# First layer norm: inverse deviation moved from the Pool queue to interleaved Vector instructions, with the node pipeline shifted earlier

A Trainium2 kernel in raw Bass, reviewed for correctness before it was run.

## The reference

~~~python
import numpy as np
import jax
import jax.numpy as jnp
def _softmax(x, axis=-1):
    return jax.nn.softmax(x, axis=axis)
def _gelu(x):
    return jax.nn.gelu(x, approximate=True)
def _silu(x):
    return jax.nn.silu(x)
def _sigmoid(x):
    return jax.nn.sigmoid(x)
def _layernorm(x, axis=-1, eps=1e-05):
    m = jnp.mean(x, axis=axis, keepdims=True)
    v = jnp.var(x, axis=axis, keepdims=True)
    return (x - m) / jnp.sqrt(v + eps)
def _scatter_add(tgt, idx, src, axis=0):
    return tgt.at[idx].add(src)
def _segment_sum(src, seg, n):
    return jax.ops.segment_sum(src, seg, n)
kernel_name = 'mk_gnn_resnorm_d2_gnn_r8_ed14ac'
def setup_inputs(seed: int=0):
    np.random.seed(seed)
    _w = jnp.asarray
    def _rec_inputs():
        import jax
        import jax.numpy as jnp
        _gk = jax.random.key(seed)
        x = -0.0003713 + 1 * jax.random.normal(jax.random.fold_in(_gk, 1), (6250, 256), jnp.float32)
        _s = jax.random.randint(jax.random.fold_in(_gk, 2), (50000,), 0, 6250, jnp.int32)
        _d = jax.random.randint(jax.random.fold_in(_gk, 3), (50000,), 0, 6250, jnp.int32)
        _loop = jnp.arange(6250, dtype=jnp.int32)
        src = jnp.concatenate([_s, _d, _loop])
        dst = jnp.concatenate([_d, _s, _loop])
        _o = jnp.argsort(dst, stable=True)
        src = src[_o]
        dst = dst[_o]
        edge_type_8 = jax.random.randint(jax.random.fold_in(_gk, 12), (106250,), 0, 8, jnp.int32)
        return (x, src, dst, edge_type_8)
    x, src, dst, edge_type_8 = _rec_inputs()
    def _L0_gnn_setup():
        import jax, jax.numpy as jnp
        import numpy as np
        N_NODES = 6250
        N_EDGES = 100000
        D_IN = 256
        D_OUT = 256
        key = jax.random.key(seed)
        k1, k2, k3, k4 = jax.random.split(key, 4)
        bound = 1.0 / np.sqrt(D_IN)
        vertex_features = jax.random.normal(k1, (N_NODES, D_IN), dtype=jnp.float32)
        edge_index = jax.random.randint(k2, (2, N_EDGES), 0, N_NODES, dtype=jnp.int32)
        w0 = jax.random.uniform(k3, (D_IN, D_OUT), minval=-bound, maxval=bound, dtype=jnp.float32)
        w1 = jax.random.uniform(k4, (D_IN, D_OUT), minval=-bound, maxval=bound, dtype=jnp.float32)
        return {'vertex_features': vertex_features, 'edge_index': edge_index, 'w0': w0, 'w1': w1}
    _L0_gnn_all = _L0_gnn_setup()
    _L0_gnn_in = {k: v for k, v in _L0_gnn_all.items() if k in ('w0', 'w1')}
    del _L0_gnn_all
    def _L1_gnn_setup():
        import jax, jax.numpy as jnp
        import numpy as np
        N, E, R, H, D = (3750, 37500, 8, 8, 32)
        IN_F = 256
        NEG_SLOPE = 0.2
        key = jax.random.key(seed)
        k = jax.random.split(key, 6)
        x = jax.random.normal(k[0], (N, IN_F), dtype=jnp.float32)
        W = jax.random.normal(k[1], (R, H * D, IN_F), dtype=jnp.float32) * 0.05
        attn_src = jax.random.normal(k[2], (H, D), dtype=jnp.float32) * 0.1
        attn_dst = jax.random.normal(k[3], (H, D), dtype=jnp.float32) * 0.1
        edge_index = jax.random.randint(k[4], (2, E), 0, N, dtype=jnp.int64) if jax.config.read('jax_enable_x64') else jax.random.randint(k[4], (2, E), 0, N, dtype=jnp.int32)
        edge_type = jax.random.randint(k[5], (E,), 0, R, dtype=edge_index.dtype)
        return dict(x=x, W=W, attn_src=attn_src, attn_dst=attn_dst, edge_index=edge_index, edge_type=edge_type)
    _L1_gnn_all = _L1_gnn_setup()
    _L1_gnn_in = {k: v for k, v in _L1_gnn_all.items() if k in ('W', 'attn_src', 'attn_dst')}
    del _L1_gnn_all
    return {'x': x, 'src': src, 'dst': dst, 'edge_type_8': edge_type_8, 'L0_gnn_w0': _L0_gnn_in['w0'], 'L0_gnn_w1': _L0_gnn_in['w1'], 'L1_gnn_W': _L1_gnn_in['W'], 'L1_gnn_attn_src': _L1_gnn_in['attn_src'], 'L1_gnn_attn_dst': _L1_gnn_in['attn_dst']}
def reference(x, src, dst, edge_type_8, L0_gnn_w0, L0_gnn_w1, L1_gnn_W, L1_gnn_attn_src, L1_gnn_attn_dst):
    import jax
    import jax.numpy as jnp
    def _L0_gnn_ref(vertex_features, edge_index, w0, w1):
        import jax, jax.numpy as jnp
        import numpy as np
        N_NODES = 6250
        N_EDGES = 100000
        D_IN = 256
        D_OUT = 256
        w0_features = vertex_features @ w0
        w1_features = vertex_features @ w1
        dst, src = (edge_index[0], edge_index[1])
        messages = w1_features[src]
        neighbours = jax.ops.segment_sum(messages, dst, num_segments=vertex_features.shape[0])
        return jax.nn.relu(w0_features + neighbours)
    def _L1_gnn_ref(x, W, attn_src, attn_dst, edge_index, edge_type):
        import jax, jax.numpy as jnp
        import numpy as np
        N, E, R, H, D = (3750, 37500, 8, 8, 32)
        IN_F = 256
        NEG_SLOPE = 0.2
        n = x.shape[0]
        r = W.shape[0]
        h, d = attn_src.shape
        h_all = jnp.einsum('nf,rof->rno', x, W).reshape(r, n, h, d)
        src, dst = (edge_index[0], edge_index[1])
        h_src = h_all[edge_type, src]
        h_dst = h_all[edge_type, dst]
        scores = jnp.einsum('ehd,hd->eh', h_src, attn_src) + jnp.einsum('ehd,hd->eh', h_dst, attn_dst)
        scores = jnp.where(scores > 0, scores, NEG_SLOPE * scores)
        amax = jnp.maximum(jax.ops.segment_max(scores, dst, num_segments=n), 0.0)
        w = jnp.exp(scores - amax[dst])
        denom = jax.ops.segment_sum(w, dst, num_segments=n) + 1e-12
        w = w / denom[dst]
        msg = h_src * w[..., None]
        out = jax.ops.segment_sum(msg, dst, num_segments=n)
        return out.reshape(n, h * d)
    edge_index = jnp.stack([src, dst])
    x = _layernorm(x + _L0_gnn_ref(x, edge_index, L0_gnn_w0, L0_gnn_w1), axis=-1)
    x = _layernorm(x + _L1_gnn_ref(x, L1_gnn_W, L1_gnn_attn_src, L1_gnn_attn_dst, edge_index, edge_type_8), axis=-1)
    return x
_drawn_inputs = setup_inputs
def setup_inputs(seed=0):
    import zlib
    import numpy as np
    out = dict(_drawn_inputs(seed))
    spreads = {}
    factors = {}
    for name, (base, spread) in spreads.items():
        noise = np.random.default_rng([zlib.crc32(name.encode()), seed]).standard_normal(out[name].shape)
        drawn = base * np.exp(spread * noise) if base else spread * noise
        out[name] = jnp.asarray(drawn.astype(out[name].dtype))
    for name, factor in factors.items():
        out[name] = (out[name] * factor).astype(out[name].dtype)
    return out
~~~

## The kernel before

This version passed the check below.

Parts that the change does not touch are left out, as marked.

~~~python
from contextlib import ExitStack
import concourse.bass as bass
from concourse import mybir
P = 128
F32 = mybir.dt.float32
BF16 = mybir.dt.bfloat16
F16 = mybir.dt.float16
I32 = mybir.dt.int32
ALU = mybir.AluOpType
ACT = mybir.ActivationFunctionType
X = mybir.AxisListType.X
BIG = 1.0e30
NO_NODE = 8191.0
LN_EPS = 1e-5
DEN_EPS = 1e-12
SLOPE = 0.2
def graph_layers(nc, x, xT, src, dst, etype, w0, w1, W, WT, attn_src, attn_dst, out):
    N, D = x.shape
    E = src.shape[0]
    R = W.shape[0]
    H, HD = attn_src.shape
    DC = D // P
    NT = -(-N // P) + 1
    NT += NT % 2
    NP_ = NT * P
    ET = -(-E // P)
    TAIL = E - (ET - 1) * P
    B = P // H
    NB = -(-(ET + NT - 2) // B)
    STEPS = B * NB
    BLK = -(-STEPS // P)
    KP = BLK * P
    FULL = (ET - 1) // P
    REST = (ET - 1) - FULL * P
    RH = R * H
    AW = D + H
    KW = 2 * P + 2
    SLOTS = B + 1
    assert D == H * HD and B * H == P
    BK = NT // 2
    SPAN = 2 * P
    KR = BLK * P
    FULLR = E // KR
    PP = 4
    TB = PP * BLK
    NBT = -(-(-(-E // KR)) // PP)
    HC = P // 2
    WW = (TB * P + BK * (2 * HC - 2)) // HC
    COLS = -(-((E + BK * (P - 1)) // P) // 8) * 8
    NG = COLS // 4
    RING = 5
    SEL = 3
    OH = COLS // 2
    MASKED = 18
    EARLY = BK - MASKED
    WIDE_AT, WAB_AT = 20, 28
    assert WW <= P and COLS <= KR and OH <= 512 and E <= P * KR and NP_ * 512 < 2 ** 24
    def dram(name, shape, dt):
        return nc.dram_tensor(name, shape, dt, kind="Internal").ap()
# ... lines 60 to 70 left out
    with ExitStack() as ctx:
        def sb(name, shape, dt):
            return ctx.enter_context(nc.sbuf_tensor(name, shape, dt))
        def sem(name):
            return ctx.enter_context(nc.semaphore(name))
        nodes = sb("nodes", [P, NT * AW], F32)
        RW = 25600
        region = sb("region", [P, RW], F32)
        ZW = 4864 + NT * RH
# ... lines 80 to 95 left out
        ps = ctx.enter_context(nc.psum_tensor("ps", [P, 8, 512], F32))
# ... lines 97 to 106 left out
        GA = 13312
# ... lines 108 to 200 left out
        tmp4 = misc[:, 112:116]
        four_i = misc[:, 128:256].bitcast(I32)
        pt_i = misc[:, 256:257].bitcast(I32)
        blk = misc[:, 264:264 + DC * 2 * H].rearrange("p (c n) -> p c n", c=DC)
        goes_f = misc[:, 192:192 + 8 * PP]
        goes_i = misc[:, 224:224 + 8 * PP].bitcast(I32)
        col_i = misc[:, 296:296 + 8 * PP].bitcast(I32)
        odd_i = misc[:, 328:328 + 8 * PP].bitcast(I32)
        goes_col = misc[:, 360:360 + 8 * PP]
        sides = misc[:, 128:128 + 16 * PP].rearrange("p (s k) -> p s k", s=2)
# ... lines 211 to 217 left out
        sel0 = [view(region, o + 4 * SPAN * n, 4, SPAN) for n in range(SEL)]; o += 4 * SPAN * SEL
        assert o <= RW
        o = 2 * COLS
        xts = [view(edge_z, o + 2 * DC * P * h, 2, DC, P) for h in range(2)]; o += 4 * DC * P
        xn = [view(edge_z, o + 2 * D * h, 2, D) for h in range(2)]; o += 4 * D
        tmp = [view(edge_z, o + 2 * D * h, 2, D) for h in range(2)]; o += 4 * D
        assert o <= 4864
        b_sb = view(edge_z, 4864, NT * RH)
        stats = [sb(f"stats{h}", [P, 6], F32) for h in range(2)]
        moments = [sb(f"moments{h}", [P, 2, 2], F32) for h in range(2)]
        veps = [sb(f"veps{h}", [P, 2], F32) for h in range(2)]
        rstd = [sb(f"rstd{h}", [P, 2], F32) for h in range(2)]
        acc = view(nodes, 0, NT * AW)
        o = 0
        rows = [view(region, o + B * AW * s, B, AW) for s in range(4)]; o += 4 * B * AW
        sel = [view(region, o + 4 * P * q, 4, P) for q in range(4)]; o += 16 * P
        apart = [view(region, o + 4 * P * h, 4, P) for h in range(2)]; o += 8 * P
        near_b = [view(region, o + B * P // 2 * h, B * P // 2).bitcast(BF16) for h in range(2)]; o += B * P
        st = [view(region, o + 4 * P * q, 4, P) for q in range(4)]; o += 16 * P
        prod = view(region, o, 8, H, R); o += 8 * RH
        bsel = [view(region, o + P * h, B, H) for h in range(2)]; o += 2 * P
        tmask = [view(region, o + B * R * h, B, R) for h in range(2)]; o += 2 * B * R
        z_c = [view(region, o + P * h, B, H) for h in range(2)]; o += 2 * P
        assert o <= RW
        o = 0
# ... lines 243 to 303 left out
        block = ctx.enter_context(nc.Block())
        ds = bass.ds
        ITN = NT // 2
        assert NT % 2 == 0
        SU = {}
        PS = {"counts": 1, "v": 2, "wide": 2, "wab": 7, "q": 8, "bucket": 9}
        IN = {"v": 2, "wide": 6, "wab": 7, "q": 9, "w_f": 10, "bucket": 12, "cells": 12}
# ... lines 311 to 316 left out
        def is_batch(b):
            return not isinstance(b, int) or 0 <= b < NB
        def in_batches(body):
            for i in range(-2, NB + 2):
                body(i)
        def on_scalar(k):
            return k % 4 == 0
        def window_ready(eng, k):
            if on_scalar(k):
                eng.wait_ge(win_a, k // 4 + 1)
            else:
                eng.wait_ge(win_v, k - k // 4)
        AT = {"pads": 0, "rows": 3, "firsts": 4, "tiles": 5, "gather": 19, "local": 22, "turn": 22, "edges": 26,
              "borders": 31, "whole": 36, "links": 43}
        USED = (E + BK * (P - 1)) // P
        NU = 10 * (BK - 1) + 6
        def done_at(t):
            return -(-(min(t + 1, BK - 1) * USED // (BK - 1)) // 4) - 1
        def turn_at(t):
            return done_at(t) + (9 if t < BK - 1 else 13)
        LATE = 25
        assert all(done_at(t) < NG for t in range(BK)) and done_at(BK - 2) == NG - 1
        def unit_at(t, k):
            return done_at(t) + (10 if t < BK - 1 else 19) + 9 * k // 10
        def units_of(t):
            return [(h, q) for h in range(2) for q in range(5) if t < BK - 1 or h == 0 or q == 4]
        @block.vector
        def _(v):
            n = [0]
            def do(ins):
                n[0] += 1
                ins.then_inc(setup, 1)
                v.wait_ge(setup, n[0])
            v.memset(src_i, NT * P).then_inc(pads_set, 1)
            v.memset(dst_i, 0).then_inc(pads_set, 1)
            v.memset(minus_half[:, :], -0.5).then_inc(pads_set, 1)
            v.wait_ge(iotas, 2)
            do(v.tensor_copy(iota_c, it_i[:, 0:COLS]))
# ... lines 355 to 357 left out
            do(v.tensor_copy(iota8[:, :], it_i[:, 0:R]))
            do(v.tensor_scalar(four_i, it_i[:, 0:P], PP // 2, PP // 2, ALU.logical_shift_right, ALU.logical_shift_left))
            SU["iotas"] = n[0]
            do(v.tensor_scalar(ident[:, :], iota_row[:, :], part[:, 0:1], None, ALU.is_equal))
            do(v.memset(ones[:, :], 1.0))
            do(v.tensor_scalar(earlier, iota_row[:, :], part[:, 0:1], None, ALU.is_gt))
            do(v.tensor_copy(batch_first, four_i))
            do(v.tensor_scalar(batch_past, batch_first, float(PP), part[:, 0:1], ALU.add, ALU.is_gt))
            do(v.tensor_scalar(batch_first, batch_first, part[:, 0:1], None, ALU.is_gt))
            for b in range(BLK):
                last = v.tensor_scalar(kf[:, b:b + 1], part[:, 0:1], float(P * b), None, ALU.add)
            do(last)
            v.wait_ge(edges_in, 16 * 6)
            do(v.tensor_scalar(loc_i, src_i, 8, None, ALU.logical_shift_right))
            v.tensor_copy(bt, loc_i).then_inc(bt_made, 1)
            v.wait_ge(bt_made, 1)
# ... lines 374 to 451 left out
            do(v.tensor_scalar(sides[:, 0, :], sides[:, 1, :], -1.0, 1.0, ALU.mult, ALU.add))
            v.tensor_scalar(part_i, v_col, 11, 4, ALU.logical_shift_right, ALU.logical_shift_left).then_inc(split_made, 1)
            v.tensor_scalar(v_col, v_col, 2047, None, ALU.bitwise_and).then_inc(split_made, 1)
            v.wait_ge(split_made, 2)
            v.tensor_copy(v_high, part_i).then_inc(split_made, 1)
            v.tensor_scalar(v_low, v_col, 2.0 ** -7, None, ALU.mult).then_inc(split_made, 1)
            v.wait_ge(sort_in, IN["q"])
            v.tensor_scalar(w_i, q_i, 6, None, ALU.logical_shift_right).then_inc(wp_made, 1)
            v.tensor_scalar(p_i, q_i, HC - 1, None, ALU.bitwise_and).then_inc(wp_made, 1)
            v.wait_ge(wp_made, 2)
# ... lines 462 to 517 left out
            for h in range(2):
                v.wait_ge(sort_in, IN["cells"] + h + 1)
                v.tensor_scalar(y_idx[:, h * OH:(h + 1) * OH], cells_i[:, h * OH:(h + 1) * OH], 9, None,
                                ALU.logical_shift_right).then_inc(y_ready, 1)
            v.wait_ge(y_ready, 2)
            do(v.tensor_scalar(cells_i, cells_i, 511, None, ALU.bitwise_and))
# ... lines 524 to 575 left out
            def borders():
# ... lines 577 to 584 left out
                do(v.tensor_copy(pi[:, 0:1], part[:, 0:1]))
                do(v.tensor_scalar(pi[:, 1:2], pi[:, 0:1], 3, None, ALU.logical_shift_right))
                do(v.tensor_scalar(pi[:, 0:1], pi[:, 0:1], H - 1, None, ALU.bitwise_and))
                do(v.tensor_copy(pj[:, 0:2], pi))
                do(v.scalar_tensor_tensor(out=pj[:, 2:3], in0=pj[:, 0:1], scalar=float(SLOTS), in1=pj[:, 1:2],
                                          op0=ALU.mult, op1=ALU.add))
                for h in range(H):
                    last = v.tensor_scalar(pick[:, h * SLOTS:(h + 1) * SLOTS], iota_row[:, 0:SLOTS], float(h * SLOTS),
                                           pj[:, 2:3], ALU.add, ALU.is_equal)
                do(last)
            def whole_steps():
                v.wait_ge(firsts_io, 16 * 3)
                do(v.tensor_tensor(kl_rows[:, :, P + 1], kl_rows[:, :, KW - 1], kl_rows[:, :, P], ALU.mult))
                SU["kl"] = n[0]
            def link_rows():
                NBX = KP // B
                v.wait_ge(links_io, 16 * 4)
                v.memset(links_x, 0.0).then_inc(links_made, 1)
                v.wait_ge(links_made, 1)
                v.tensor_copy(links_x[0:NBX, 0, :, 1:SLOTS],
                              links_c[0:NBX, 0, :].unsqueeze(1).to_broadcast([NBX, H, B])).then_inc(links_made, 1)
                v.tensor_copy(links_x[0:NBX, 1, :, 0:B],
                              links_c[0:NBX, 1, :].unsqueeze(1).to_broadcast([NBX, H, B])).then_inc(links_made, 1)
            bucket_regs = [v.alloc_register(f"bucket{k}") for k in range(16)]
            v.wait_ge(sort_in, IN["bucket"])
            v.wait_ge(y_done, NT)
            def add_columns(g, bucket):
                for u in range(4):
                    k = 4 * g + u
                    v.wait_ge(segs0, k + 1)
                    if k:
                        v.wait_ge(added0, k)
                    into = sums0[:, ds(bucket[u] * (2 * D), 2 * D)]
                    v.tensor_tensor(into, ps[:, u, :], into, ALU.add).then_inc(added0, 1)
            def node_sums(t, at_bucket):
                par = t % 2
                x1 = tmp[par]
                v.wait_ge(xt_in[par], 16 * (t // 2 + 1 + (ITN + 1 - par) // 2))
                v.wait_ge(added0, 4 * done_at(t) + 4)
                if t >= 2:
                    v.wait_ge(xn_made, 2 * t - 2)
                v.scalar_tensor_tensor(out=x1, in0=sums0[:, ds(at_bucket * (2 * D), 2 * D)].rearrange("p (t n) -> p t n", t=2),
                                       scalar=0.0, in1=x_two[par], op0=ALU.max, op1=ALU.add).then_inc(relu_made, 1)
                v.wait_ge(relu_made, t + 1)
                for h in range(2):
                    v.bn_stats(stats[h][:, :], x1[:, h, :]).then_inc(stats_made, 1)
                for h in range(2):
                    v.wait_ge(stats_made, 2 * t + h + 1)
                    v.sem_inc(stats_seen, 1)
                    v.bn_aggr(moments[par][:, h, :], stats[h][:, :]).then_inc(aggr_made, 1)
                v.wait_ge(aggr_made, 2 * t + 2)
                v.tensor_scalar(veps[par][:, :], moments[par][:, :, 1], LN_EPS, None, ALU.add).then_inc(veps_made, 1)
            def normalise(t):
                par = t % 2
                v.wait_ge(rstd_made, t + 1)
                if t >= 2:
                    v.wait_ge(xt_ps, t - 1)
                    v.wait_ge(x1_kept[par], 16 * (t // 2))
                for h in range(2):
                    v.tensor_scalar(xn[par][:, h, :], tmp[par][:, h, :], moments[par][:, h, 0:1],
                                    rstd[par][:, h:h + 1], ALU.subtract, ALU.mult).then_inc(xn_made, 1)
            pad_rows()
            v.wait_ge(jobs_made, 1)
            job_regs = [v.alloc_register(f"sum_job{k}") for k in range(BK - 1)]
            v.load(job_regs, job_row[0:1, 0:BK - 1])
            jobs = [v.snap(r, min_val=0, max_val=BK - 2) for r in job_regs] + [BK - 1]
            for g in range(NG + LATE):
                if g < NG:
                    if g % 4 == 0:
                        some = min(16, COLS - 4 * g)
                        v.load(bucket_regs[0:some], bucket_row[0:1, 4 * g:4 * g + some])
                        bucket = [v.snap(r, min_val=0, max_val=BK - 1) for r in bucket_regs[0:some]]
                    add_columns(g, bucket[4 * (g % 4):4 * (g % 4) + 4])
                if g == AT["rows"]:
                    edge_rows()
                if g == AT["tiles"]:
                    step_tiles()
                if AT["tiles"] < g <= AT["tiles"] + BLK:
                    step_tiles_of(g - AT["tiles"] - 1)
                if g == AT["local"]:
                    step_places()
                if AT["turn"] < g <= AT["turn"] + 2 * BLK and (g - AT["turn"]) % 2 == 0:
                    turned_places((g - AT["turn"]) // 2 - 1)
                if g == AT["edges"]:
                    edge_features()
                if g == AT["borders"]:
                    borders()
                if g == AT["whole"]:
                    whole_steps()
                if g == AT["links"]:
                    link_rows()
                for t in range(BK):
                    if g == done_at(t) + 1:
                        node_sums(t, jobs[t])
                    if g == done_at(t) + 8:
                        normalise(t)
            v.memset(acc, 0.0).then_inc(acc_zero, 1)
            v.wait_ge(h_stored, 16 * (NT - 1))
            for h in range(2):
                v.wait_ge(x1_kept[h], 16 * ((ITN + 1 - h) // 2))
            v.memset(back, 0.0)
            v.memset(lev, 0.0).then_inc(begun, 1)
            v.wait_ge(begun, 1)
            v.wait_ge(acc_zero, 1)
            v.sem_inc(peaked, 2)
            v.sem_inc(added, 4)
            v.sem_inc(carry_kept, 1)
            v.sem_inc(sum_made, 2)
            def mask(b):
                v.tensor_tensor(tmask[b % 2], type_t[:, ds(B * b, B)].unsqueeze(2).to_broadcast([P, B, R]),
                                iota8[:, :].unsqueeze(1).to_broadcast([P, B, R]), ALU.is_equal).then_inc(mask_made, 1)
            def select(b, half):
                v.wait_ge(mask_made, b + 1)
                v.wait_ge(b_made, 4 * b + 2 * half + 2)
                if b + half:
                    v.wait_ge(bsel_made, 2 * b + half)
                v.tensor_tensor(prod, ps[:, 5 + half, :].rearrange("p (u h r) -> p u h r", u=8, h=H),
                                tmask[b % 2][:, 8 * half:8 * half + 8, :].unsqueeze(2).to_broadcast([P, 8, H, R]),
                                ALU.mult).then_inc(prod_made, 1)
            def selected(b, half):
                v.wait_ge(prod_made, 2 * b + half + 1)
                v.tensor_reduce(bsel[b % 2][:, 8 * half:8 * half + 8, :], prod, X, ALU.add).then_inc(bsel_made, 1)
            scores = ps[:, 7, 0:P]
            levels = ps[:, 7, 2 * P:4 * P].rearrange("p (a k h) -> p a h k", a=2, h=H)
# ... lines 709 to 736 left out
            tile_regs = [v.alloc_register(f"sum_tile{k}") for k in range(B)]
            def tiles_of(b, half):
                regs = tile_regs[8 * half:8 * half + 8]
                v.load(regs, tile_row[0:1, ds(B * b + 8 * half, 8)])
# ... lines 741 to 863 left out
            def mean_values(it):
                if it >= 8 and it % 2 == 0:
                    v.wait_ge(x2_ps, it // 2 - 3)
                elif it >= 8:
                    v.wait_ge(fin_made, 2 * it - 14)
                v.tensor_tensor(res[it % 8].rearrange("p t (h d) -> p t h d", h=H),
# ... lines 870 to 874 left out
                v.wait_ge(x1_in[it % 8], 16 * (it // 8 + 1))
                v.tensor_tensor(res[it % 8], res[it % 8], x1_back[it % 8], ALU.add).then_inc(sum_made, 1)
            def residual_stats(it):
                par = it % 2
                if par:
                    v.wait_ge(sum_made, it // 2 + 3)
                else:
                    v.wait_ge(x2_ps, it // 2 + 1)
                v.wait_ge(aggr_made, 2 * (ITN + it))
                for h in range(2):
                    v.bn_stats(stats[h][:, :], res[it % 8][:, h, :] if par else ps[:, it // 2 % 4, h * D:(h + 1) * D]).then_inc(stats_made, 1)
                if it >= 4:
                    v.wait_ge(rstd_made, ITN + 4 * (it - 4) + 4)
                for h in range(2):
                    v.wait_ge(stats_made, 2 * (ITN + it) + h + 1)
                    v.sem_inc(stats_seen, 1)
                    v.bn_aggr(moments_at[it % 4][:, h, :], stats[h][:, :]).then_inc(aggr_made, 1)
            mean_values(0)
            mean_values(1)
            for it in range(ITN):
                if it + 2 < ITN:
                    mean_values(it + 2)
                if it + 1 < ITN and it % 2 == 0:
                    add_first(it + 1)
                residual_stats(it)
        @block.sync
        def _(sp):
# ... lines 902 to 986 left out
            def load_nodes(t):
# ... lines 988 to 990 left out
                if t < BK - 1:
                    sp.dma_start(x_two[par], x[ds(jobs[t] * (2 * P), 2 * P), :]
                                 .rearrange("(t p) n -> p t n", p=P)).then_inc(xt_in[par], 16)
                else:
                    sp.dma_start(x_two[par][0:N - 2 * t * P, 0, :], x[2 * t * P:N, :]).then_inc(xt_in[par], 16)
            def keep_nodes(t):
                par = t % 2
                sp.wait_ge(xn_made, 2 * t + 2)
                sp.dma_start(x1_d[ds(jobs[t] * (2 * P), 2 * P), :].rearrange("(t p) n -> p t n", p=P),
                             xn[par]).then_inc(x1_kept[par], 16)
            assert BK == ITN and (2 * ITN - 1) * P > N - P and N <= (2 * ITN - 1) * P
            for c in range(NG + LATE):
                if c == AT["rows"]:
# ... lines 1004 to 1007 left out
                    last_edges()
                if c == AT["borders"]:
                    first_steps()
                if c == AT["whole"]:
                    store_links()
                if AT["whole"] < c <= AT["whole"] + 2 * H and (c - AT["whole"]) % 2 == 0:
                    store_kl((c - AT["whole"]) // 2 - 1)
                if c == AT["links"]:
                    store_levels()
                for t in range(BK):
                    if c == max(0, done_at(t) - 8):
                        load_nodes(t)
                    if c == done_at(t) + 8:
                        keep_nodes(t)
            sp.wait_ge(kl_kept, 16 * H)
            sp.wait_ge(near_kept, 16)
            sp.wait_ge(links_io, 16 * 5)
            sp.wait_ge(begun, 1)
            def load_places(b, par):
                sp.dma_start(near_b[par], near_d[ds(B * P * b, B * P)].partition_broadcast(P)).then_inc(near_in[par], 16)
            def load_steps(b, par):
                sp.wait_ge(peaked, b + 1)
                sp.dma_start(kl[par], kl_d[ds(P * b, P), :]).then_inc(kl_in[par], 16)
                sp.dma_start(links[par].rearrange("p a n -> p (a n)"),
                             level_d[ds(b, 1), :].rearrange("a n -> (a n)").partition_broadcast(P)).then_inc(links_in[par], 16)
            def load_ahead(b, par, turns):
                load_steps(b, par)
# ... lines 1035 to 1041 left out
            def load_x1(it):
                if 2 <= it < 8:
                    sp.wait_ge(b_made, 4 * NB)
                elif it >= 8 and it % 2 == 0:
                    sp.wait_ge(x2_ps, it // 2 - 3)
                elif it >= 8:
                    sp.wait_ge(sum_made, it // 2 - 1)
                sp.dma_start(x1_back[it % 8], x1_d[ds(2 * it * P, 2 * P), :]
                             .rearrange("(t p) n -> p t n", p=P)).then_inc(x1_in[it % 8], 16)
            def store_out(it):
                for h in range(2):
                    sp.wait_ge(fin_made, 2 * it + h + 1)
                    sp.dma_start(out[ds((2 * it + h) * P, P), :], fin[2 * (it % 4) + h]).then_inc(stored[it % 4], 16)
            for it in range(7):
                load_x1(it)
            for it in range(7, ITN):
                load_x1(it)
                store_out(it - 7)
            for it in range(ITN - 7, ITN - 1):
                store_out(it)
            sp.wait_ge(fin_made, NT - 1)
            sp.dma_start(out[(NT - 2) * P:N, :], fin[2 * ((ITN - 1) % 4)][0:N - (NT - 2) * P, :]).then_inc(stored[(ITN - 1) % 4], 16)
            for n in range(4):
                sp.wait_ge(stored[n], 32 * ((ITN + 2 - n) // 4) + (16 if n == (ITN - 1) % 4 else 0))
        @block.gpsimd
        def _(g):
# ... lines 1068 to 1071 left out
            def gather_columns(c):
                if c >= RING:
                    g.wait_ge(segs0, 4 * (c - RING) + 4)
                for u in range(4):
                    k = 4 * c + u
                    g.indirect_dma_start(rows0[c % RING][:, u, :], None, y_d,
                                         bass.IndirectOffsetOnAxis(ap=y_idx[:, k:k + 1], axis=0),
                                         bounds_check=node_bound, oob_is_err=True).then_inc(gath0[c % RING], 16)
            def gather_step_rows():
                g.wait_ge(setup, SU["tiles"])
                g.wait_ge(rows_stored, 16)
                for b in range(BLK):
                    g.indirect_dma_start(step_f[:, b, :], None, edge_rows_d,
                                         bass.IndirectOffsetOnAxis(ap=i_i[:, b:b + 1], axis=0),
                                         bounds_check=KP - 1, oob_is_err=True).then_inc(step_rows, 16)
            for h in range(2):
                g.wait_ge(y_stored[h], 16 * ((ITN + 1 - h) // 2))
            g.wait_ge(y_ready, 1)
            def inverse_deviation(t):
                par = t % 2
                g.wait_ge(veps_made, t + 1)
                if t >= 2:
                    g.wait_ge(xn_made, 2 * t - 2)
                g.tensor_tensor(rstd[par][:, :], veps[par][:, :], minus_half[:, :], ALU.pow).then_inc(rstd_made, 1)
            for c in range(NG + LATE):
                if c < NG:
                    if 4 * c <= OH < 4 * c + 4:
                        g.wait_ge(y_ready, 2)
                    gather_columns(c)
                if c == AT["gather"]:
                    gather_step_rows()
                for t in range(BK):
                    if c == done_at(t) + 7:
                        inverse_deviation(t)
            g.wait_ge(h_stored, 16 * (NT - 1))
            ha_rows = ha_d.rearrange("n (r w) -> (n r) w", w=AW)
            def gather(b, s):
                for q in range(4):
                    g.wait_ge(segs, B * b + 4 * q + 4)
                    g.sem_inc(pool_turns, 1)
                    for u in range(4):
                        k = 4 * q + u
                        g.indirect_dma_start(rows[s][:, k, :], None, ha_rows,
                                             bass.IndirectOffsetOnAxis(ap=idx_t[:, B * b + k:B * b + k + 1], axis=0),
                                             bounds_check=row_bound, oob_is_err=True).then_inc(gath[s][q], 16)
            g.wait_ge(begun, 1)
            for b in range(NB):
                gather(b, b % 4)
            def finish(it):
                n = it % 4
                g.wait_ge(aggr_made, 2 * (ITN + it) + 2)
                if it >= 4:
                    g.wait_ge(fin_made, 2 * it - 6)
                g.tensor_scalar(veps_at[n], moments_at[n][:, :, 1], LN_EPS, None, ALU.add).then_inc(rstd_made, 1)
                g.tensor_scalar(minus_mean[n], moments_at[n][:, :, 0], -1.0, None, ALU.mult).then_inc(rstd_made, 1)
                g.wait_ge(rstd_made, ITN + 4 * it + 1)
                g.tensor_tensor(rstd_at[n], veps_at[n], minus_half[:, :], ALU.pow).then_inc(rstd_made, 1)
                g.wait_ge(rstd_made, ITN + 4 * it + 3)
                g.tensor_tensor(shift[n], minus_mean[n], rstd_at[n], ALU.mult).then_inc(rstd_made, 1)
            for it in range(ITN):
                finish(it)
        @block.scalar
        def _(a):
            def by_blocks(row):
                return row.rearrange("p (t b) -> p b t", b=BLK)
            def keep_products(tile):
                par, h = tile // 2 % 2, tile % 2
                a.wait_ge(y_ps, tile + 1)
                if tile >= 4 and h == 0:
                    a.wait_ge(y_stored[par], 16 * ((tile // 2 - 2) // 2 + 1))
                a.copy(y_two[par][:, h, :], ps[:, tile % 2, 0:D]).then_inc(y_kept, 1)
                a.copy(sums0[:, tile * D:(tile + 1) * D], ps[:, tile % 2, D:2 * D]).then_inc(y_done, 1)
            keep_products(0)
            a.wait_ge(setup, SU["iotas"])
# ... lines 1146 to 1160 left out
            for tile in range(EARLY, NT):
# ... lines 1162 to 1167 left out
                if tile == WAB_AT:
                    a.wait_ge(sort_ps, PS["wab"])
                    wps = ps[:, 6, 0:DC * 2 * RH].rearrange("p (c r a h) -> p c r a h", c=DC, r=R, a=2)
                    for c in range(DC):
                        a.copy(wab[:, c, 0:RH].rearrange("p (r h) -> p r h", r=R), wps[:, c, :, 0, :])
                        last = a.copy(wab[:, c, RH:2 * RH].rearrange("p (h r) -> p r h", r=R), wps[:, c, :, 1, :])
                    last.then_inc(sort_in, 1)
            a.copy(grid_p, iota_row[:, 0:HC].unsqueeze(2).to_broadcast([P, HC, 2])).then_inc(grids_made, 1)
            a.copy(grid_w, iota_row[:, 0:WW].unsqueeze(2).to_broadcast([P, WW, 2])).then_inc(grids_made, 1)
# ... lines 1177 to 1183 left out
            def windows_of(k):
# ... lines 1185 to 1187 left out
                for j in range(TB):
                    last = a.activation(to[:, j, :], iota_row[:, 0:WW], ACT.Abs, bias=w_f[:, TB * k + j:TB * k + j + 1],
                                        scale=-1.0)
                last.then_inc(s_near, 1)
                a.wait_ge(s_near, BK - MASKED + k // 4 + 1 + max(k - 2, 0))
                a.activation(to, to, ACT.Relu, bias=ones[:, 0:1], scale=-1.0).then_inc(win_a, 1)
# ... lines 1194 to 1201 left out
            for k in range(NBT):
# ... lines 1203 to 1205 left out
                if k == 2:
                    a.wait_ge(sort_ps, PS["bucket"])
                    a.copy(bucket_row[0:1, 0:512], ps[0:1, 0, :]).then_inc(sort_in, 1)
                    a.copy(bucket_row[0:1, 512:KR], ps[0:1, 1, 0:KR - 512]).then_inc(sort_in, 1)
# ... lines 1210 to 1213 left out
            def column_one_hots(c):
                if c >= SEL:
                    a.wait_ge(segs0, 4 * (c - SEL) + 4)
                for u in range(4):
                    last = a.activation(sel0[c % SEL][:, u, :], iota_n[:, :], ACT.Abs,
                                        bias=y_local[:, 4 * c + u:4 * c + u + 1], scale=-1.0)
                last.then_inc(sel0_near, 1)
                a.wait_ge(sel0_near, c + 1)
                a.activation(sel0[c % SEL].rearrange("p u n -> p (u n)"), sel0[c % SEL].rearrange("p u n -> p (u n)"), ACT.Relu,
# ... lines 1223 to 1232 left out
            LONE = 2 * min(t for t in range(BK) if unit_at(t, 0) >= NG) - 1
# ... lines 1234 to 1236 left out
            def copy_unit(t, n, h, q):
# ... lines 1238 to 1241 left out
                if q < 4:
                    if q == 0 and tile <= LONE:
                        a.wait_ge(h_stored, 16 * tile)
                    elif q == 0:
                        a.wait_ge(segs0, COLS)
                    a.copy(own[:, 2 * q:2 * q + 2, 0:D],
                           ps[:, bank, :].rearrange("p (r n) -> p r n", r=2)).then_inc(unit_copied, 1)
# ... lines 1249 to 1257 left out
                else:
                    a.copy(b_sb[:, ds(jobs[t] * (2 * RH) + h * RH, RH)], ps[:, bank, RH:2 * RH]).then_inc(unit_copied, 1)
            unit = 0
            for c in range(NG + LATE + 1):
# ... lines 1262 to 1283 left out
            def distances(b, q):
                for u in range(4):
                    last = a.activation(apart[q % 2][:, u, :], iota_row[:, :], ACT.Abs,
                                        bias=local_t[:, ds(B * b + 4 * q + u, 1)], scale=-1.0)
                last.then_inc(aparts, 1)
            def one_hots(b, q):
                a.wait_ge(aparts, 4 * b + q + 1)
# ... lines 1291 to 1313 left out
                if ahead:
                    node_one_hots(i + 2, 2)
                if summing:
                    one_hots(i - 1, 3)
                if c:
                    a.wait_ge(drop_made, 2 * i + 2)
                    a.activation(factor, drop, ACT.Exp).then_inc(factors, 1)
                    a.wait_ge(shifted, i + 1)
                    a.activation(e_row, s_row[h], ACT.Exp).then_inc(exps, 1)
            in_batches(batch)
            def normalise(it):
                par = it % 2
                a.wait_ge(rstd_made, ITN + 4 * it + 4)
                if it >= 4:
                    a.wait_ge(stored[it % 4], 32 * (it // 4))
                for h in range(2):
                    a.activation(fin[2 * (it % 4) + h], res[it % 8][:, h, :] if par else ps[:, it // 2 % 4, h * D:(h + 1) * D],
                                 ACT.Identity, bias=shift[it % 4][:, h:h + 1], scale=rstd_at[it % 4][:, h:h + 1]).then_inc(fin_made, 1)
            for it in range(ITN):
                normalise(it)
        @block.tensor
        def _(t):
            def turn_rows(row, bank):
                for b in range(BLK):
                    mm = t.transpose(ps[:, bank + b // 4, (b % 4) * P:(b % 4) * P + P], row[:, b * P:b * P + P], ident[:, :])
                return mm
            t.wait_ge(w_in, 32)
            def products(tile):
# ... lines 1342 to 1407 left out
            for k in range(NBT):
                move(k)
                if k == 1:
                    t.wait_ge(setup, SU["bucket"])
                    t.wait_ge(y_done, NT)
                    for b in range(BLK):
# ... lines 1414 to 1418 left out
            settle(NBT - 1)
            t.wait_ge(sort_in, IN["bucket"])
            def sum_columns(c):
                t.wait_ge(gath0[c % RING], 64 * (c // RING + 1))
                t.wait_ge(sel0_made, c + 1)
                for u in range(4):
                    if c:
                        t.wait_ge(added0, 4 * (c - 1) + u + 1)
                    for h in range(2):
                        mm = t.matmul(ps[:, u, h * D:(h + 1) * D], lhsT=sel0[c % SEL][:, u, h * P:(h + 1) * P],
                                      rhs=rows0[c % RING][:, u, :], start=True, stop=True)
                    mm.then_inc(segs0, 1)
            def first_edges():
                t.wait_ge(setup, SU["firsts"])
# ... lines 1433 to 1444 left out
            def turn_nodes(job):
                par = job % 2
                t.wait_ge(xn_made, 2 * job + 2)
                if job:
                    t.wait_ge(xts_made, job)
# ... lines 1450 to 1486 left out
            t.wait_ge(steps_stored, 32)
            t.wait_ge(added0, COLS)
            t.wait_ge(unit_copied, NU)
            t.wait_ge(begun, 1)
            t.sem_inc(segs, 64)
            tile_regs = [t.alloc_register(f"score_tile{k}") for k in range(B)]
            def tiles_of(b, half):
                regs = tile_regs[8 * half:8 * half + 8]
                t.load(regs, tile_row[0:1, ds(B * b + 8 * half, 8)])
# ... lines 1496 to 1572 left out
def kernel(x, src, dst, edge_type_8, L0_gnn_w0, L0_gnn_w1, L1_gnn_W, L1_gnn_attn_src, L1_gnn_attn_dst):
# ... lines 1574 to 1587 left out
    aps = {k: nc.dram_tensor(k + "_in", a.shape, mybir.dt.from_np(a.dtype), kind="ExternalInput").ap()
           for k, a in arrays.items()}
    out = nc.dram_tensor("out", (n, d), F32, kind="ExternalOutput").ap()
# ... lines 1591 to 1594 left out
~~~

## The change

The first layer norm's 1/sqrt(var + eps) was one `pow` on GpSimd, queued among that engine's indirect gathers. The change computes it on the Vector engine with the bit-shift estimate and three Newton steps. These are split into eleven small instructions and slotted between the column additions, so that their waits overlap useful work. With the result ready sooner, normalise, store, transpose and projection of each node pair all move three groups earlier.

~~~diff
--- before.py
+++ after.py
@@ -226,8 +226,9 @@
         stats = [sb(f"stats{h}", [P, 6], F32) for h in range(2)]
         moments = [sb(f"moments{h}", [P, 2, 2], F32) for h in range(2)]
         veps = [sb(f"veps{h}", [P, 2], F32) for h in range(2)]
         rstd = [sb(f"rstd{h}", [P, 2], F32) for h in range(2)]
+        curve = [sb(f"curve{h}", [P, 2], F32) for h in range(2)]
         acc = view(nodes, 0, NT * AW)
         o = 0
         rows = [view(region, o + B * AW * s, B, AW) for s in range(4)]; o += 4 * B * AW
         sel = [view(region, o + 4 * P * q, 4, P) for q in range(4)]; o += 16 * P
@@ -332,13 +333,16 @@
         NU = 10 * (BK - 1) + 6
         def done_at(t):
             return -(-(min(t + 1, BK - 1) * USED // (BK - 1)) // 4) - 1
         def turn_at(t):
-            return done_at(t) + (9 if t < BK - 1 else 13)
+            return done_at(t) + (6 if t < BK - 1 else 10)
         LATE = 25
+        INVERSE = 11
+        def inverse_at(t, step):
+            return done_at(t) + 2 + step // 4, step % 4
         assert all(done_at(t) < NG for t in range(BK)) and done_at(BK - 2) == NG - 1
         def unit_at(t, k):
-            return done_at(t) + (10 if t < BK - 1 else 19) + 9 * k // 10
+            return done_at(t) + (7 if t < BK - 1 else 16) + 9 * k // 10
         def units_of(t):
             return [(h, q) for h in range(2) for q in range(5) if t < BK - 1 or h == 0 or q == 4]
         @block.vector
         def _(v):
@@ -607,16 +611,34 @@
                               links_c[0:NBX, 1, :].unsqueeze(1).to_broadcast([NBX, H, B])).then_inc(links_made, 1)
             bucket_regs = [v.alloc_register(f"bucket{k}") for k in range(16)]
             v.wait_ge(sort_in, IN["bucket"])
             v.wait_ge(y_done, NT)
-            def add_columns(g, bucket):
-                for u in range(4):
-                    k = 4 * g + u
-                    v.wait_ge(segs0, k + 1)
-                    if k:
-                        v.wait_ge(added0, k)
-                    into = sums0[:, ds(bucket[u] * (2 * D), 2 * D)]
-                    v.tensor_tensor(into, ps[:, u, :], into, ALU.add).then_inc(added0, 1)
+            def add_column(k, bucket):
+                v.wait_ge(segs0, k + 1)
+                if k:
+                    v.wait_ge(added0, k)
+                into = sums0[:, ds(bucket * (2 * D), 2 * D)]
+                v.tensor_tensor(into, ps[:, k % 4, :], into, ALU.add).then_inc(added0, 1)
+            def inverse_deviation(t, step):
+                par = t % 2
+                root, half = rstd[par][:, :], curve[par][:, :]
+                if step:
+                    v.wait_ge(rstd_made, INVERSE * t + step)
+                else:
+                    v.wait_ge(veps_made, t + 1)
+                    if t >= 2:
+                        v.wait_ge(xn_made, 2 * t - 2)
+                if step == 0:
+                    last = v.tensor_scalar(root.bitcast(I32), veps[par][:, :].bitcast(I32), 1, None, ALU.logical_shift_right)
+                elif step == 1:
+                    last = v.tensor_scalar(root.bitcast(I32), root.bitcast(I32), -1.0, float(0x5F3759DF), ALU.mult, ALU.add)
+                elif step % 3 == 2:
+                    last = v.scalar_tensor_tensor(out=half, in0=root, scalar=-0.5, in1=root, op0=ALU.mult, op1=ALU.mult)
+                elif step % 3 == 0:
+                    last = v.tensor_tensor(half, half, veps[par][:, :], ALU.mult)
+                else:
+                    last = v.scalar_tensor_tensor(out=root, in0=half, scalar=1.5, in1=root, op0=ALU.add, op1=ALU.mult)
+                last.then_inc(rstd_made, 1)
             def node_sums(t, at_bucket):
                 par = t % 2
                 x1 = tmp[par]
                 v.wait_ge(xt_in[par], 16 * (t // 2 + 1 + (ITN + 1 - par) // 2))
@@ -635,9 +657,9 @@
                 v.wait_ge(aggr_made, 2 * t + 2)
                 v.tensor_scalar(veps[par][:, :], moments[par][:, :, 1], LN_EPS, None, ALU.add).then_inc(veps_made, 1)
             def normalise(t):
                 par = t % 2
-                v.wait_ge(rstd_made, t + 1)
+                v.wait_ge(rstd_made, INVERSE * (t + 1))
                 if t >= 2:
                     v.wait_ge(xt_ps, t - 1)
                     v.wait_ge(x1_kept[par], 16 * (t // 2))
                 for h in range(2):
@@ -653,9 +675,15 @@
                     if g % 4 == 0:
                         some = min(16, COLS - 4 * g)
                         v.load(bucket_regs[0:some], bucket_row[0:1, 4 * g:4 * g + some])
                         bucket = [v.snap(r, min_val=0, max_val=BK - 1) for r in bucket_regs[0:some]]
-                    add_columns(g, bucket[4 * (g % 4):4 * (g % 4) + 4])
+                for u in range(4):
+                    if g < NG:
+                        add_column(4 * g + u, bucket[4 * (g % 4) + u])
+                    for t in range(BK):
+                        for step in range(INVERSE):
+                            if inverse_at(t, step) == (g, u):
+                                inverse_deviation(t, step)
                 if g == AT["rows"]:
                     edge_rows()
                 if g == AT["tiles"]:
                     step_tiles()
@@ -675,9 +703,9 @@
                     link_rows()
                 for t in range(BK):
                     if g == done_at(t) + 1:
                         node_sums(t, jobs[t])
-                    if g == done_at(t) + 8:
+                    if g == done_at(t) + 5:
                         normalise(t)
             v.memset(acc, 0.0).then_inc(acc_zero, 1)
             v.wait_ge(h_stored, 16 * (NT - 1))
             for h in range(2):
@@ -883,9 +911,9 @@
                 v.wait_ge(aggr_made, 2 * (ITN + it))
                 for h in range(2):
                     v.bn_stats(stats[h][:, :], res[it % 8][:, h, :] if par else ps[:, it // 2 % 4, h * D:(h + 1) * D]).then_inc(stats_made, 1)
                 if it >= 4:
-                    v.wait_ge(rstd_made, ITN + 4 * (it - 4) + 4)
+                    v.wait_ge(rstd_made, INVERSE * BK + 4 * (it - 4) + 4)
                 for h in range(2):
                     v.wait_ge(stats_made, 2 * (ITN + it) + h + 1)
                     v.sem_inc(stats_seen, 1)
                     v.bn_aggr(moments_at[it % 4][:, h, :], stats[h][:, :]).then_inc(aggr_made, 1)
@@ -1016,9 +1044,9 @@
                     store_levels()
                 for t in range(BK):
                     if c == max(0, done_at(t) - 8):
                         load_nodes(t)
-                    if c == done_at(t) + 8:
+                    if c == done_at(t) + 5:
                         keep_nodes(t)
             sp.wait_ge(kl_kept, 16 * H)
             sp.wait_ge(near_kept, 16)
             sp.wait_ge(links_io, 16 * 5)
@@ -1086,24 +1114,15 @@
                                          bounds_check=KP - 1, oob_is_err=True).then_inc(step_rows, 16)
             for h in range(2):
                 g.wait_ge(y_stored[h], 16 * ((ITN + 1 - h) // 2))
             g.wait_ge(y_ready, 1)
-            def inverse_deviation(t):
-                par = t % 2
-                g.wait_ge(veps_made, t + 1)
-                if t >= 2:
-                    g.wait_ge(xn_made, 2 * t - 2)
-                g.tensor_tensor(rstd[par][:, :], veps[par][:, :], minus_half[:, :], ALU.pow).then_inc(rstd_made, 1)
             for c in range(NG + LATE):
                 if c < NG:
                     if 4 * c <= OH < 4 * c + 4:
                         g.wait_ge(y_ready, 2)
                     gather_columns(c)
                 if c == AT["gather"]:
                     gather_step_rows()
-                for t in range(BK):
-                    if c == done_at(t) + 7:
-                        inverse_deviation(t)
             g.wait_ge(h_stored, 16 * (NT - 1))
             ha_rows = ha_d.rearrange("n (r w) -> (n r) w", w=AW)
             def gather(b, s):
                 for q in range(4):
@@ -1123,11 +1142,11 @@
                 if it >= 4:
                     g.wait_ge(fin_made, 2 * it - 6)
                 g.tensor_scalar(veps_at[n], moments_at[n][:, :, 1], LN_EPS, None, ALU.add).then_inc(rstd_made, 1)
                 g.tensor_scalar(minus_mean[n], moments_at[n][:, :, 0], -1.0, None, ALU.mult).then_inc(rstd_made, 1)
-                g.wait_ge(rstd_made, ITN + 4 * it + 1)
+                g.wait_ge(rstd_made, INVERSE * BK + 4 * it + 1)
                 g.tensor_tensor(rstd_at[n], veps_at[n], minus_half[:, :], ALU.pow).then_inc(rstd_made, 1)
-                g.wait_ge(rstd_made, ITN + 4 * it + 3)
+                g.wait_ge(rstd_made, INVERSE * BK + 4 * it + 3)
                 g.tensor_tensor(shift[n], minus_mean[n], rstd_at[n], ALU.mult).then_inc(rstd_made, 1)
             for it in range(ITN):
                 finish(it)
         @block.scalar
@@ -1322,9 +1341,9 @@
                     a.activation(e_row, s_row[h], ACT.Exp).then_inc(exps, 1)
             in_batches(batch)
             def normalise(it):
                 par = it % 2
-                a.wait_ge(rstd_made, ITN + 4 * it + 4)
+                a.wait_ge(rstd_made, INVERSE * BK + 4 * it + 4)
                 if it >= 4:
                     a.wait_ge(stored[it % 4], 32 * (it // 4))
                 for h in range(2):
                     a.activation(fin[2 * (it % 4) + h], res[it % 8][:, h, :] if par else ps[:, it // 2 % 4, h * D:(h + 1) * D],
~~~

## The check

The check is the build for the chip, then a run in the instruction-level simulator with its race detector on. The run must end, and the outputs must be finite and agree with the reference within bounds. The ways it can end:

A. it passes
B. a data race: two accesses to the same memory (SBUF, PSUM or DRAM) that nothing orders, a PSUM bank conflict among them
C. a semaphore race: a wait that different increments can meet, or an increment or clear that is not ordered with a wait and can change what the wait sees
D. deadlock or hang: instructions wait on each other for ever, whether the build finds the cycle, the simulator stops, or the run times out
E. NaN or inf turns up in an output or on the way
F. wrong values: finite, but they differ from the reference by more than the check allows
G. a read of memory that was never written or still holds another tile's data, or an access out of bounds
H. the build refuses the kernel: no space, an operand or instruction that the hardware rules do not allow, or a check of the builder such as low-precision accumulation
I. the chip stops the program with an error

## The review, before the run

**Numerics.** Step 0 shifts the float bits right by one. Step 1 forms `0x5F3759DF - i` with `ALU.mult` and `ALU.add` on int32. The Trainium skill's "VectorE: DVE Perf Modes" says integer operands go through fp32 and are exact only below 2^24. The seed is therefore rounded by about 64 to 128 units of the last bit, roughly 1.5e-5 relative. That is far below the seed's own error of a few percent. Steps 2–10 are three rounds of `half = -0.5*root*root`, `half *= veps`, `root = (half + 1.5)*root`, which is the correct Newton form and reaches fp32 accuracy. Safe.

**Buffers.** `rstd[par]` is rewritten at step 0 only after `v.wait_ge(xn_made, 2 * t - 2)`, which covers `normalise(t - 2)`. `curve[par]` is private to the Vector queue and ordered by the `rstd_made` chain. `veps[par]` is rewritten by `node_sums(t + 2)`, which waits on `xn_made` for `normalise(t)`, after the last Newton step. The new tiles are two floats wide. Safe.

**Later counts.** The second norm's waits change from `ITN + ...` to `INVERSE * BK + ...` on Vector, GpSimd and Scalar. With BK = ITN = 25 the base is 275 = 11 * 25, so the totals agree.

**Shifted schedule.** `normalise` sits at `done_at + 5`, after the last step at `done_at + 4`. `keep_nodes` is at +5, and for t < BK - 1 the turn is at +6 and the units start at +7 (+10 and +16 for the last pair). All of these keep their relative order; `keep_nodes` and the turn still wait on `xn_made`, and the units follow the turn through `xts_made`. `LONE` is recomputed from `unit_at`. The omitted bodies leave a little doubt about PSUM reuse.

**Interleaving of node pairs on `rstd_made`.** This place deserves the least trust. The step wait is `v.wait_ge(rstd_made, INVERSE * t + step)`. It assumes that all eleven steps of every earlier `t` have been issued before step 1 of `t`. That needs `done_at(t + 1) >= done_at(t) + 3`.

The numbers are N = 6250, NT = 50, BK = 25, E = 106250, USED = 854, COLS = 856 and NG = 214. `done_at` gives 8, 17, 26, 35 and so on, with spacing of 8 or 9, so pairs 0 to 23 do not overlap.

The last pair differs. `done_at` uses `min(t + 1, BK - 1)`, so t = 23 and t = 24 both give 24 * 854 // 24 = 854, and `done_at` is 213 for both. `inverse_at(23, step)` and `inverse_at(24, step)` are therefore the same slot for every step. The loop `for t in range(BK): for step in range(INVERSE)` issues them alternately:

- Before g = 215, `rstd_made` is 11 * 23 = 253.
- At (215, 0), t = 23 step 0 raises it to 254, then t = 24 step 0 raises it to 255.
- At (215, 1), t = 23 step 1 waits for 254, passes, and raises it to 256.
- At (215, 1), t = 24 step 1 waits for 11 * 24 + 1 = 265.

The remaining nine steps of t = 23, which would carry the count further, stand behind that wait in the same in-order Vector queue. The only other incrementer visible is GpSimd's `finish`. It comes after `g.wait_ge(h_stored, 16 * (NT - 1))` and `g.wait_ge(begun, 1)`, and Vector sets `begun` only after this loop. Nothing can raise the count from 256 to 265, so Vector stops for good. Sync (`keep_nodes`), Tensor (`turn_nodes`) and Scalar then starve behind it.

The earlier version was immune. Each pair was a single GpSimd instruction, so two pairs in the same slot still incremented in order of `t`, and `normalise` waited for `t + 1`. `node_sums` and `normalise` also share a slot for 23 and 24, but each call finishes one `t` before the next.

No line separates the two pairs. The existing assertion `done_at(BK - 2) == NG - 1` in fact confirms that t = 23 finishes in the last group, which is also the group `done_at` gives for t = 24.

Chances: A 3%, B 2%, C 2%, D 89%, E 0.5%, F 1%, G 0.5%, H 2%, I 0%.

Forecast: D

## The result

The version deadlocked.

~~~text
DeadlockException: Deadlock detected!
simulate(): machine quiescent with 18 timeline(s) still parked — deadlock:
  core 0 I-11476: parked on SemWait { wait: SyncWait { sync_type: semaphore, id: 156, ant_name: Some("rstd_made"), wait_mode: sem_ge_imm, wait_value: Some(265), wait_reg: None }, receive_overhead_ns: 7 }
  core 0 I-11478: parked on DeviceAcquire { device: Engine { engine: DVE, component: WAIT_STAGE }, role: OTHER, parts: DeviceParts { mask: 65535, mode: 0 } }
  core 0 I-11480: parked on DeviceAcquire { device: Engine { engine: DVE, component: WAIT_STAGE }, role: OTHER, parts: DeviceParts { mask: 65535, mode: 0 } }
  core 0 I-11482: parked on DeviceAcquire { device: Engine { engine: DVE, component: WAIT_STAGE }, role: OTHER, parts: DeviceParts { mask: 65535, mode: 0 } }
  core 0 I-11484: parked on DeviceAcquire { device: Engine { engine: DVE, component: WAIT_STAGE }, role: OTHER, parts: DeviceParts { mask: 65535, mode: 0 } }
  core 0 I-11486: parked on DeviceAcquire { device: Engine { engine: DVE, component: WAIT_STAGE }, role: OTHER, parts: DeviceParts { mask: 65535, mode: 0 } }
  core 0 I-11488: parked on DeviceAcquire { device: Engine { engine: DVE, component: WAIT_STAGE }, role: OTHER, parts: DeviceParts { mask: 65535, mode: 0 } }
  core 0 I-11490: parked on DeviceAcquire { device: Engine { engine: DVE, component: WAIT_STAGE }, role: OTHER, parts: DeviceParts { mask: 65535, mode: 0 } }
  core 0 I-11492: parked on DeviceAcquire { device: Engine { engine: DVE, component: WAIT_STAGE }, role: OTHER, parts: DeviceParts { mask: 65535, mode: 0 } }
  core 0 I-11500: parked on DeviceAcquire { device: Engine { engine: DVE, component: ISSUE_QUEUE }, role: OTHER, parts: DeviceParts { mask: 65535, mode: 0 } }
  core 0 I-25817: parked on SemWait { wait: SyncWait { sync_type: semaphore, id: 157, ant_name: Some("xn_made"), wait_mode: sem_ge_imm, wait_value: Some(48), wait_reg: None }, receive_overhead_ns: 0 }
  core 0 I-27154: parked on SemWait { wait: SyncWait { sync_type: semaphore, id: 162, ant_name: Some("h_stored"), wait_mode: sem_ge_imm, wait_value: Some(784), wait_reg: None }, receive_overhead_ns: 8 }
  core 0 I-32125: parked on SemWait { wait: SyncWait { sync_type: semaphore, id: 158, ant_name: Some("xt_ps"), wait_mode: sem_ge_imm, wait_value: Some(24), wait_reg: None }, receive_overhead_ns: 8 }
  core 0 I-32127: parked on DeviceAcquire { device: Engine { engine: Activation, component: WAIT_STAGE }, role: OTHER, parts: DeviceParts { mask: 65535, mode: 0 } }
  core 0 I-40476: 
~~~

## The repair

A later version passed the same check. Against the failing version:

~~~diff
--- before.py
+++ after.py
@@ -332,19 +332,19 @@
         USED = (E + BK * (P - 1)) // P
         NU = 10 * (BK - 1) + 6
         def done_at(t):
             return -(-(min(t + 1, BK - 1) * USED // (BK - 1)) // 4) - 1
         def turn_at(t):
             return done_at(t) + (6 if t < BK - 1 else 10)
         LATE = 25
         INVERSE = 11
         def inverse_at(t, step):
-            return done_at(t) + 2 + step // 4, step % 4
+            return done_at(t) + (2 if t < BK - 1 else 5) + step // 4, step % 4
         assert all(done_at(t) < NG for t in range(BK)) and done_at(BK - 2) == NG - 1
         def unit_at(t, k):
             return done_at(t) + (7 if t < BK - 1 else 16) + 9 * k // 10
         def units_of(t):
             return [(h, q) for h in range(2) for q in range(5) if t < BK - 1 or h == 0 or q == 4]
         @block.vector
         def _(v):
             n = [0]
             def do(ins):
@@ -698,19 +698,19 @@
                 if g == AT["borders"]:
                     borders()
                 if g == AT["whole"]:
                     whole_steps()
                 if g == AT["links"]:
                     link_rows()
                 for t in range(BK):
                     if g == done_at(t) + 1:
                         node_sums(t, jobs[t])
-                    if g == done_at(t) + 5:
+                    if g == done_at(t) + (5 if t < BK - 1 else 8):
                         normalise(t)
             v.memset(acc, 0.0).then_inc(acc_zero, 1)
             v.wait_ge(h_stored, 16 * (NT - 1))
             for h in range(2):
                 v.wait_ge(x1_kept[h], 16 * ((ITN + 1 - h) // 2))
             v.memset(back, 0.0)
             v.memset(lev, 0.0).then_inc(begun, 1)
             v.wait_ge(begun, 1)
             v.wait_ge(acc_zero, 1)
@@ -1039,19 +1039,19 @@
                 if c == AT["whole"]:
                     store_links()
                 if AT["whole"] < c <= AT["whole"] + 2 * H and (c - AT["whole"]) % 2 == 0:
                     store_kl((c - AT["whole"]) // 2 - 1)
                 if c == AT["links"]:
                     store_levels()
                 for t in range(BK):
                     if c == max(0, done_at(t) - 8):
                         load_nodes(t)
-                    if c == done_at(t) + 5:
+                    if c == done_at(t) + (5 if t < BK - 1 else 8):
                         keep_nodes(t)
             sp.wait_ge(kl_kept, 16 * H)
             sp.wait_ge(near_kept, 16)
             sp.wait_ge(links_io, 16 * 5)
             sp.wait_ge(begun, 1)
             def load_places(b, par):
                 sp.dma_start(near_b[par], near_d[ds(B * P * b, B * P)].partition_broadcast(P)).then_inc(near_in[par], 16)
             def load_steps(b, par):
                 sp.wait_ge(peaked, b + 1)
~~~

## Which parts matter

Each of these was run through the same check:

- only the part of the repair at lines 341 to 341 (from `return done_at(t) + 2 + step // 4, step % 4`) of the failing version: deadlocked, as before
- only the part of the repair at lines 707 to 707 (from `if g == done_at(t) + 5:`) of the failing version: deadlocked, as before
- only the part of the repair at lines 1048 to 1048 (from `if c == done_at(t) + 5:`) of the failing version: deadlocked, as before
- the repair without its part at lines 341 to 341 (from `return done_at(t) + 2 + step // 4, step % 4`) of the failing version: deadlocked, as before
- the repair without its part at lines 707 to 707 (from `if g == done_at(t) + 5:`) of the failing version: deadlocked, as before
- the repair without its part at lines 1048 to 1048 (from `if c == done_at(t) + 5:`) of the failing version: passed the check

## Why

The fault is the slot rule `return done_at(t) + 2 + step // 4, step % 4`, taken together with the count `v.wait_ge(rstd_made, INVERSE * t + step)`. The count is valid only if all eleven steps of every earlier `t` stand before step 1 of `t` in the Vector queue. The slot rule keeps pairs apart only when their `done_at` values differ by at least three groups.

`done_at` uses `min(t + 1, BK - 1)`. With BK = 25 and USED = 854, t = 23 and t = 24 both give 24 * 854 // 24 = 854, so `done_at` is 213 for both. Pair 22 has `done_at` 204, and its last step falls in group 208. It is finished well before group 215.

At g = 215 `rstd_made` holds 11 * 23 = 253. The code order is then:

- u = 0: step 0 of t = 23 raises it to 254, and step 0 of t = 24 to 255.
- u = 1: step 1 of t = 23 waits for 254, passes and raises it to 256. Step 1 of t = 24 waits for 11 * 24 + 1 = 265.
- u = 2 onwards: steps 2 to 10 of t = 23, alternating with those of t = 24.

The waiter stands ahead of the instructions that would raise the count, in one in-order queue. GpSimd's `finish`, which also increments `rstd_made`, stands behind `g.wait_ge(h_stored, 16 * (NT - 1))` and `g.wait_ge(begun, 1)`. Vector issues the increment of `begun` only after this loop.

The tool's message matches: a wait on `rstd_made` with value 265, with DVE instructions parked behind it on `WAIT_STAGE` and `ISSUE_QUEUE`. The other named waits follow from it. `normalise(23)` sits behind the stuck wait, so `xn_made` stays at 46. Among the printed lines, the wait for 48 fits `2 * job + 2` in `turn_nodes(23)` or `2 * t + 2` in `keep_nodes(23)`; the message does not say which. The wait for `h_stored` at 784 equals 16 * (NT - 1). The wait for `xt_ps` at 24 is on a line left out above.

Two parts of the repair are needed.

- **Line 341** moves the last pair's steps to groups 218 to 220. Pair 23 occupies 215 to 217, so the count is 264 before step 0 of t = 24 and the formula holds. Without this part the order above is unchanged, and that run deadlocked.
- **Line 707** moves `normalise(24)` from group 218 to 221. With line 341 alone, `normalise(24)` is issued in group 218 after only steps 0 to 3 of t = 24. It waits for 11 * 25 = 275 at a count of 268, ahead of steps 4 to 10. Line 341 alone deadlocked, and so did the repair without line 707.

The repair without line 1048 passed, so that line plays no part in the cure. `keep_nodes(24)` waits on `xn_made` in the Sync queue. Issued at group 218 it stays behind `keep_nodes(23)`, and no later `AT` job is queued behind it. Lines 341 and 707 together are the smallest repair that a run shows.

These two lines cure the fault: each wait on `rstd_made` in that Vector loop now stands after the increments it counts. The messages of the partial runs are not printed, so the wait that stopped line 341 alone is derived from the code.

## On a chip

Yes, the chip would hang as well. The Trainium skill's page on TensorE says that the Vector queue is strict FIFO, and by the code's order the increments needed to reach 265 stand behind the wait in that queue. No chip run is shown.

## The review in hindsight

The review forecast D and found the cause. The deciding step was to compute `done_at` for the last two pairs instead of trusting the regular spacing of 8 or 9: "`done_at` is 213 for both". It then counted the Vector queue slot by slot to "t = 24 step 1 waits for 11 * 24 + 1 = 265", the value in the tool's message.

It also stated the condition the counts rely on, `done_at(t + 1) >= done_at(t) + 3`. It closed the way out through GpSimd's `finish`, which is held behind `begun`. Its remark on why one `pow` per pair tolerated a shared slot explains why the version before passed with the same `done_at`. The runs show no flaw in the argument.

## What to carry to other kernels

When one instruction becomes a chain of counted steps on an in-order queue, check that no two chains sharing the semaphore interleave. A wait of the form steps * t + step needs every earlier chain to be complete in code order. Evaluate the schedule function at its ends, where a `min` or a ceiling can give two trips the same slot. When a chain is moved later, check that its consumer in the same queue still stands behind its last step: here the moved chain still deadlocked while `normalise` kept its old slot.
